# A change to a kernel

A Trainium2 kernel in raw Bass. Each change is traced through the code before it is run; then its result is given, and at the end why.

## The inputs

From the reference program:

~~~python
kernel_name = 'mk_recurrent_d2_jaxref_r8_09fd78'
~~~

The reference program's inputs, by name, type and shape:

~~~text
L0_attn_x: float32 [8, 256, 256]
L0_attn_Wq: float32 [256, 256]
L0_attn_Wk: float32 [256, 64]
L0_attn_Wv: float32 [256, 64]
L0_attn_Wo: float32 [256, 256]
L0_ffn_norm_w: float32 [256]
L0_ffn_gate_w: float32 [16, 256]
L0_ffn_gate_b: float32 [16]
L0_ffn_w1: float32 [16, 512, 256]
L0_ffn_b1: float32 [16, 512]
L0_ffn_w2: float32 [16, 256, 256]
L0_ffn_b2: float32 [16, 256]
L1_attn_wq: float32 [256, 256]
L1_attn_wk: float32 [256, 256]
L1_attn_wv: float32 [256, 256]
L1_attn_wo: float32 [256, 256]
L1_ffn_wq_gate: int32 [704, 256]
L1_ffn_s_gate: float32 [704]
L1_ffn_wq_up: int32 [704, 256]
L1_ffn_s_up: float32 [704]
L1_ffn_wq_down: int32 [256, 704]
L1_ffn_s_down: float32 [256]
~~~

## The kernel

This version passes the check below. Parts that the changes do not touch are left out, as marked.

~~~python
from contextlib import ExitStack
import numpy as np
import concourse.bass as bass
from concourse import mybir
ALU = mybir.AluOpType
ACT = mybir.ActivationFunctionType
AX = mybir.AxisListType
F32 = mybir.dt.float32
F32R = mybir.dt.float32r
BF16 = mybir.dt.bfloat16
I32 = mybir.dt.int32
U32 = mybir.dt.uint32
P = 128
B, T, D = 8, 256, 256
QT = T // P
KC = D // P
NT = B * QT
H0, G0, HD0 = 32, 8, 8
H1, HD1 = 16, 16
E, TOPK, I = 16, 4, 256
BLOCKS = NT * TOPK + E - 1
# ... lines 22 to 30 left out
def build(nc, a, out):
# ... lines 32 to 35 left out
    with ExitStack() as ctx:
        def sb(name, shape, dt=F32):
            return ctx.enter_context(nc.sbuf_tensor(name, shape, dt))
# ... lines 39 to 41 left out
        m["ident"] = sb("ident", [P, P])
# ... lines 43 to 55 left out
        m["bank"] = [ctx.enter_context(nc.psum_tensor(f"bank{i}", [P, 512], F32)) for i in range(8)]
# ... lines 57 to 61 left out
class Chain:
    def __init__(self, eng, sem, base=0):
        self.eng, self.sem, self.base, self.n = eng, sem, base, 0
    def then(self, ins):
        self.n += 1
        ins.then_inc(self.sem, 1)
        return ins
    def wait(self):
        self.eng.wait_ge(self.sem, self.base + self.n)
    def link(self, ins):
        self.then(ins)
        self.wait()
# ... lines 74 to 77 left out
    for _ in range(4):
        c.link(nc.vector.tensor_tensor(w, y, y, ALU.mult))
        c.link(nc.vector.scalar_tensor_tensor(out=w, in0=w, scalar=-0.5, in1=v, op0=ALU.mult, op1=ALU.mult))
        c.link(nc.vector.scalar_tensor_tensor(out=y, in0=w, scalar=1.5, in1=y, op0=ALU.add, op1=ALU.mult))
def route(nc, a, m, tokens, t_rows):
    x, mr, bank = m["x"], m["mean_rstd"], m["bank"]
    CH = 4
    with ExitStack() as ctx:
        def sb(name, shape, dt=F32):
            return ctx.enter_context(nc.sbuf_tensor(name, shape, dt))
# ... lines 88 to 98 left out
        xn = sb("xn_r", [P, QT, D])
# ... lines 100 to 120 left out
        before = sb("before", [P, P], BF16)
# ... lines 122 to 127 left out
        zeros = sb("zeros", [BLOCKS, P], U32)
        block = ctx.enter_context(nc.Block())
        @block.sync
        def _(sp):
# ... lines 132 to 134 left out
            for c in range(NT // CH):
                sp.dma_start(x[:, c * CH:(c + 1) * CH, :], xv[:, c * CH:(c + 1) * CH, :]).then_inc(s["x_in"], 16)
                if c == 0:
                    n = 0
                    for dst, src in ((m["ident"][:], a["ident"]), (m["ident_bf"][:], a["ident_bf"]),
# ... lines 140 to 146 left out
                        sp.dma_start(dst, src).then_inc(s["consts_in"], 16)
# ... lines 148 to 150 left out
            for dst, src in ((m["w_qkv"][:], a["wqkv0"].rearrange("(c p) n -> p c n", p=P)),
                             (m["w_o"][:], a["wo0"].rearrange("(c p) n -> p c n", p=P)),
                             (m["cos"][:], a["cos"]), (m["sin"][:], a["sin"])):
                sp.dma_start(dst, src).then_inc(s["attention_in"], 16)
# ... lines 155 to 160 left out
            sp.dma_start(tokens.rearrange("(n p) o -> n (p o)", p=P), zeros[:]).then_inc(s["dma_zero"], 16)
# ... lines 162 to 164 left out
        def _(pool):
            pool.memset(zeros[:], 0).then_inc(s["pool_set"], 1)
        @block.tensor
        def _(pe):
# ... lines 169 to 188 left out
        def _(act):
# ... lines 190 to 193 left out
            act.activation(ex[:], ex[:], ACT.Exp).then_inc(s["exp_out"], 1)
        @block.vector
        def _(dve):
# ... lines 197 to 223 left out
            with dve.Fori(0, B) as b:
                dve.wait_ge(s["t_turned"], 1 + b)
                dve.wait_ge(s["t_stored"], 1 + 16 * b)
                for i in range(QT):
                    n = b * QT + i
                    dve.tensor_scalar(xn[:, i, :], x[:, bass.ds(n, 1), :].rearrange("p o d -> p (o d)"),
                                      mr[:, 0, bass.ds(n, 1)], mr[:, 1, bass.ds(n, 1)],
                                      ALU.subtract, ALU.mult).then_inc(s["vec"], 1)
# ... lines 232 to 236 left out
                dve.tensor_tensor(lg[:, bass.ds(b * QT, QT), 0:E], bank[1][:, 0:QT * E].rearrange("p (i e) -> p i e", i=QT),
                                  gate_b[:].unsqueeze(1).broadcast_to([P, QT, E]), ALU.add).then_inc(s["logits"], 1)
# ... lines 239 to 249 left out
            dve.tensor_tensor(ex[:], lg[:, :, 0:E], top[:, :, 0:1].broadcast_to([P, NT, E]),
                              ALU.subtract).then_inc(s["exp_in"], 1)
# ... lines 252 to 274 left out
            dve.tensor_scalar(m["slots"][:, 0:NT, :], best[:, :, 0:TOPK], -1.0, None, ALU.add).then_inc(s["counted"], 2)
# ... lines 276 to 284 left out
def weave(attention, other, steps):
    tick, attending, beside = 0, True, True
    while attending or beside:
        if attending:
            attending = next(attention, "end") != "end"
        for _ in range(steps.get(tick, 0) if attending else 1):
            beside = beside and next(other, "end") != "end"
        tick += 1
def batches(eng, batch):
# ... lines 294 to 297 left out
    batch(B - 1, done, done // 2, BLOCKS - done)
def layer0(nc, a, m, tokens, t_rows, y_rows, s_rows):
    x, mr, bank = m["x"], m["mean_rstd"], m["bank"]
    S, C, MISC, HB, TB, YB = bank[0:2], bank[2:4], bank[4], bank[5], bank[6], bank[7]
    RING = bank[0:4]
    HJ = H0 // 4
    QKV = D + 2 * G0 * HD0
    ROT = D + G0 * HD0
    ROW_FILLS, KEY_FILLS = 3 * HJ, 3 * G0
    EXPERTS_AT = {1: 1, 2: 3, 3: 4, 33: 4, 66: 1, 67: 2, 68: 2, 69: 2,
                  **{t: 1 for t in range(10, 33, 2)}, **{t: 1 for t in range(35, 66, 2)}}
    with ExitStack() as ctx:
# ... lines 310 to 316 stand in the diff
        s = sems(nc, ctx, ["weights_in", "experts_in", "parts", "set", "bias_steps", "gathered_even", "gathered_odd",
                          "scattered", "tokens_back", "tokens_f", "tokens_turned", "blocks_known"] + counts)
        gathered = [s["gathered_even"], s["gathered_odd"]]
        w_qkv, w_o, cos, sin = m["w_qkv"], m["w_o"], m["cos"], m["sin"]
# ... lines 321 to 344 stand in the diff
        rows_no = sb("rows_no", [P, 2], U32)
        carrier = sb("carrier0", [P, 2])
        rowsT = sb("rowsT", [P, KC * P])
        gate = sb("gate", [P, I])
        lin = sb("lin", [P, I])
        tanh = sb("tanh", [P, I])
        actd = sb("actd", [P, I])
# ... lines 352 to 364 stand in the diff
            for k in range(KC):
                sp.dma_start(w1[:, k, :], a["w1"][k * P:(k + 1) * P, :]).then_inc(s["experts_in"], 16)
            sp.wait_ge(s["parts"], 6)
            for k in range(KC):
                sp.dma_start(w2[:, k, :], a["w2"][k * P:(k + 1) * P, :]).then_inc(s["experts_in"], 16)
            def batch(b, first, pairs, blocks):
                def attention():
                    def send_shift(g):
                        sp.wait_ge(s["key_scores"], 1 + KEY_FILLS * b + 3 * max(g - 1, 0))
                        if g == 0:
                            sp.wait_ge(s["max_rows"], 1 + 2 * b + 2)
                        sp.dma_start(m["shift"][0:1, g % 2, :, :].bitcast(F32),
                                     nmaxT[4 * g:4 * g + 4, :].bitcast(F32)).then_inc(shift_in[g % 2], 16)
                    for _ in range(33):
# ... lines 379 to 382 left out
                    for g in range(G0):
                        if 1 <= g < G0 - 1:
                            send_shift(g + 1)
                        for _ in range(4):
# ... lines 387 to 393 left out
                def experts():
                    yield
                    for k in range(blocks + 1 if blocks else 0):
# ... lines 397 to 402 left out
                        if k >= 1:
                            sp.wait_ge(s["y_made"], 1 + first + k)
                            sp.dma_start(y_rows[bass.ds((first + k - 1) * P, P), :], y[:]).then_inc(s["y_stored"], 16)
# ... lines 406 to 411 left out
            sp.wait_ge(s["y_stored"], 1 + 16 * BLOCKS)
        @block.gpsimd
        def _(pool):
            def gather(n, u):
                nc.gpsimd.tensor_copy(rows_no[:, u:u + 1], m["block_tokens"][:, bass.ds(n, 1)]).then_inc(s["picked"], 1)
                pool.wait_ge(s["picked"], 1 + 2 * n + 2)
                nc.gpsimd.tensor_tensor(carrier[:, 1:2], carrier[:, 0:1], carrier[:, 0:1], ALU.add).then_inc(s["picked"], 1)
                nc.gpsimd.indirect_dma_start(rows_in[:, u, :], None, t_rows,
                                             bass.IndirectOffsetOnAxis(rows_no[:, u:u + 1], 0)).then_inc(gathered[u], 16)
# ... lines 421 to 427 left out
            pool.dma_start(back[:], tokens.rearrange("(n p) o -> n (p o)", p=P)).then_inc(s["tokens_back"], 16)
# ... lines 429 to 441 left out
            pool.wait_ge(gathered[0], 16 * ((BLOCKS + 1) // 2))
            pool.wait_ge(gathered[1], 16 * (BLOCKS // 2))
        @block.tensor
        def _(pe):
            pe.wait_ge(s["weights_in"], 16 * 4)
            def batch(b, first, pairs, blocks):
                def attention():
# ... lines 449 to 458 left out
                    pe.wait_ge(s["ctx_out"], 1 + 4 * b)
# ... lines 460 to 466 left out
                    pe.wait_ge(s["probs"], 1 + KEY_FILLS * b)
# ... lines 468 to 485 left out
                    for f in range(ROW_FILLS):
                        hj, u = f // 3, f % 3
                        if f >= 4:
                            pe.wait_ge(s["row_max"], 1 + ROW_FILLS * b + f - 3)
                        o = RING[f % 4]
                        if u == 0:
                            pe.matmul(o[:], qT[:, hj, 0:P], kT[:, hj // 4, :, 0:P], start=True, stop=False)
                            ins = pe.matmul(o[:], m["ident_bf"][:], m["row_mask"][:].unsqueeze(1).broadcast_to([P, 4, P]),
                                            start=False, stop=True)
                        else:
                            pe.matmul(o[:], qT[:, hj, P:T], kT[:, hj // 4, 2 * u - 2:2 * u, :], start=True, stop=False)
                            ins = pe.matmul(o[:].rearrange("p (g t) -> p g t", g=2)[:, :, P:T], m["ident_bf"][:],
                                            m["row_mask"][:].unsqueeze(1).broadcast_to([P, 2, P]), start=False, stop=True)
                        ins.then_inc(s["row_scores"], 1)
                        yield
                    pe.wait_ge(s["row_max"], 1 + ROW_FILLS * b + ROW_FILLS)
                    for i in range(QT):
                        ins = pe.transpose(MISC[0:H0, i * P:(i + 1) * P], nmax[:, i, :], m["ident"][:])
# ... lines 504 to 517 stand in the diff
                            pe.wait_ge(s["max_rows"], 1 + 2 * b + 2)
                        else:
                            pe.wait_ge(s["ctx_norm"], 1 + 4 * b + n)
                        for j in range(4):
                            ins = pe.transpose(MISC[:, j * P:(j + 1) * P], ctx_sb[:, n % 2, j * P:(j + 1) * P], m["ident"][:])
                        ins.then_inc(s["ctx_turned"], 1)
                    for g in range(G0):
                        pe.wait_ge(shift_in[g % 2], 1 + 16 * (G0 // 2 * b + g // 2 + 1))
                        for u in range(3):
                            f = 3 * g + u
                            if f >= 2:
                                pe.wait_ge(s["probs"], 1 + KEY_FILLS * b + f - 1)
                            o = S[f % 2]
# ... lines 531 to 541 left out
                            ins.then_inc(s["key_scores"], 1)
# ... lines 543 to 550 left out
                    context(G0 - 1)
# ... lines 552 to 556 left out
                    pe.wait_ge(s["ctx_norm"], 1 + 4 * b + 4)
                    for r in range(QT):
                        for i in range(QT):
                            ins = pe.matmul(MISC[:, r * D:(r + 1) * D], cx[:, i, r * P:(r + 1) * P], w_o[:, i, :],
                                            start=(i == 0), stop=(i == QT - 1))
# ... lines 562 to 568 stand in the diff
                        n = first + k
                        pe.wait_ge(gathered[k % 2], 16 * (pairs + k // 2 + 1))
                        pe.wait_ge(s["rows_cols"], 1 + n)
                        for c in range(KC):
                            ins = pe.transpose(TB[:, c * P:(c + 1) * P], rows_in[:, k % 2, c * P:(c + 1) * P], m["ident"][:])
# ... lines 574 to 577 left out
                    for k in range(blocks + 1 if blocks else 0):
                        n = first + k
                        if k < blocks:
                            if k == 0:
                                pe.wait_ge(s["experts_in"], 64)
                            e = pe.value_load(m["block_expert"][0:1, bass.ds(n, 1)], min_val=0, max_val=E - 1)
# ... lines 584 to 590 stand in the diff
                            ins.then_inc(s["hidden"], 1)
                            yield
                        if k >= 1:
                            pe.wait_ge(s["acted"], 1 + n)
                            pe.wait_ge(s["y_made"], 1 + n - 1)
                            for c in range(KC):
                                ins = pe.transpose(YB[:, D + c * P:D + (c + 1) * P], actd[:, c * P:(c + 1) * P], m["ident"][:])
                            ins.then_inc(s["act_turned"], 1)
                            yield
                        if k < blocks:
                            if k + 1 < blocks:
                                turn_rows(k + 1)
                            yield
# ... lines 604 to 610 stand in the diff
                            ins.then_inc(s["y_psum"], 1)
                            yield
                expert = [None, None]
                weave(attention(), experts(), EXPERTS_AT)
            batches(pe, batch)
        @block.scalar
        def _(act):
            def batch(b, first, pairs, blocks):
                def attention():
                    yield
                    act.wait_ge(s["xn_turned"], 1 + b + 1)
                    act.activation(xnT[:].rearrange("p k t -> p (k t)"), MISC[:], ACT.Copy).then_inc(s["xn_cols"], 1)
# ... lines 623 to 630 left out
                    for _ in range(1 + ROW_FILLS + 1):
                        yield
                    for g in range(G0):
                        for u in range(3):
                            f = 3 * g + u
# ... lines 636 to 646 stand in the diff
                        yield
                    evacuate(1)
                    yield
                    yield
# ... lines 651 to 653 left out
                    act.activation(s_sb[:].rearrange("p i d -> p (i d)"), MISC[:], ACT.Copy).then_inc(s["s_made"], 1)
                    yield
                def evacuate(h):
                    act.wait_ge(s["ctx_psum"], 1 + G0 * b + 4 * h + 4)
                    act.wait_ge(s["ctx_turned"], 1 + 4 * b + 2 * h)
                    for i in range(QT):
                        act.activation(ctx_sb[:, i, :], C[i][:], ACT.Copy).then_inc(s["ctx_out"], 1)
                def experts():
                    def copy_rows(k):
# ... lines 663 to 665 left out
                        act.activation(rowsT[:], TB[:, 0:KC * P], ACT.Copy).then_inc(s["rows_cols"], 1)
# ... lines 667 to 669 left out
                    for k in range(blocks + 1 if blocks else 0):
                        n = first + k
                        if k < blocks:
                            act.wait_ge(s["gate_in"], 1 + n + 1)
                            act.wait_ge(s["mid"], 1 + n)
                            act.activation(tanh[:], gate[:], ACT.Tanh, scale=ALPHA / 2).then_inc(s["tanh_done"], 1)
                            yield
                        if k >= 1:
                            act.wait_ge(s["act_turned"], 1 + n)
                            act.wait_ge(s["y_psum"], 1 + n - 1)
                            act.activation(actT[:], YB[:, D:D + KC * P], ACT.Copy).then_inc(s["act_cols"], 1)
# ... lines 681 to 685 left out
                        if k >= 1:
                            act.wait_ge(s["y_psum"], 1 + n)
                            act.wait_ge(s["y_stored"], 1 + 16 * (n - 1))
                            act.activation(y[:], YB[:, 0:D], ACT.Copy).then_inc(s["y_made"], 1)
                            yield
                weave(attention(), experts(), EXPERTS_AT)
            batches(act, batch)
        @block.vector
        def _(dve):
# ... lines 695 to 703 stand in the diff
                V.tensor_copy(bias[:], b12).then_inc(s["parts"], 1)
                dve.wait_ge(s["parts"], 4)
                V.tensor_tensor(left, b12, bias[:], ALU.subtract).then_inc(s["bias_steps"], 1)
                dve.wait_ge(s["bias_steps"], 1)
                V.tensor_copy(half, left).then_inc(s["bias_steps"], 1)
# ... lines 709 to 715 stand in the diff
                    dve.wait_ge(s["qkv_psum"], 1 + QT * b + i + 1)
                    if i == 0:
                        dve.wait_ge(s["ctx_psum"], 1 + G0 * b)
# ... lines 719 to 731 stand in the diff
                    k4 = ks[:, i, :].rearrange("p (n r c d) -> p n r c d", r=2, c=2, d=HD0)
# ... lines 733 to 738 stand in the diff
                    dve.wait_ge(s["stacked"], 1 + 2 * b + i + 1)
                    dve.wait_ge(s["rot"], 1 + 2 * b + i + 1)
                def normalise(n):
# ... lines 742 to 754 stand in the diff
                                        mr[:, 0, bass.ds(n, 1)], mr[:, 1, bass.ds(n, 1)],
                                        ALU.subtract, ALU.mult).then_inc(s["xn_made"], 1)
                    yield
                    yield
# ... lines 759 to 764 left out
                    for _ in range(4):
                        yield
                    dve.wait_ge(s["k_turned"], 1 + b + 1)
                    for g in range(4):
                        r = slice(32 * g, 32 * g + 32)
                        V.tensor_copy(kT[r, :, g, :], MISC[r, :].rearrange("p (h t) -> p h t", h=2)).then_inc(s["k_cols"], 1)
                    yield
                    for f in range(ROW_FILLS):
# ... lines 773 to 775 left out
                        dve.wait_ge(s["row_scores"], 1 + ROW_FILLS * b + f + 1)
                        heads = nmax[:].rearrange("p i (h g j) -> p i h g j", h=2, g=4)
                        if u == 0:
                            dst, src = heads[:, 0, h, :, j], o[:].rearrange("p (g t) -> p g t", g=4)
                        else:
                            dst, src = heads[:, 1, h, 2 * u - 2:2 * u, j], o[:].rearrange("p (g t) -> p g t", g=2)
                        V.tensor_reduce(dst, src, AX.X, ALU.max, negate=True).then_inc(s["row_max"], 1)
                        yield
                    dve.wait_ge(s["max_turned"], 1 + b + 1)
                    for u in range(2):
                        dve.wait_ge(shift_in[u], 1 + 16 * (G0 // 2) * b)
                    V.tensor_copy(nmaxT[:, 0:T], MISC[0:H0, 0:T]).then_inc(s["max_rows"], 1)
# ... lines 788 to 794 stand in the diff
                        if g == 6:
                            normalise(1)
                        yield
                    yield
                    normalise(2)
                    yield
                    normalise(3)
# ... lines 802 to 808 stand in the diff
                def experts():
                    yield
                    for k in range(blocks + 1 if blocks else 0):
                        n = first + k
                        if k < blocks:
                            dve.wait_ge(s["hidden"], 1 + n + 1)
                            dve.wait_ge(s["acted"], 1 + n)
                            V.tensor_scalar(gate[:], HB[:, 0:I], LIMIT, None, ALU.min).then_inc(s["gate_in"], 1)
                            V.tensor_scalar(lin[:], HB[:, I:2 * I], LIMIT, -LIMIT, ALU.min, ALU.max).then_inc(s["lin_in"], 1)
                            dve.wait_ge(s["lin_in"], 1 + n + 1)
                            V.tensor_scalar(lin[:], lin[:], 1.0, 0.5, ALU.add, ALU.mult).then_inc(s["lin_scaled"], 1)
# ... lines 820 to 822 left out
                        if k < blocks:
                            dve.wait_ge(s["tanh_done"], 1 + n + 1)
                            dve.wait_ge(s["act_turned"], 1 + n)
                            V.scalar_tensor_tensor(out=actd[:], in0=tanh[:], scalar=1.0, in1=gate[:],
                                                   op0=ALU.add, op1=ALU.mult).then_inc(s["mid"], 1)
# ... lines 828 to 837 left out
    for tick, _ in enumerate(attention):
# ... lines 839 to 842 left out
def layer1(nc, a, m, y_rows, s_rows, out):
    x, mr, bank = m["x"], m["mean_rstd"], m["bank"]
    S, C, MISC, HIDDEN, DOWN = bank[0:2], bank[2:4], bank[4], bank[5:7], bank[7]
    RING = bank[0:4]
    PAIRS, GROUPS = H1 // 2, H1 // 4
    HEAD_AT = {28: 0, 32: 1, 35: 2, 38: 3}
    FFN_AT = {3: 1, 4: 1, 9: 1, 20: 1, 26: 2, 43: 1, 44: 1}
    ROW_FILLS, KEY_FILLS = GROUPS + PAIRS, 3 * GROUPS
    CHOICES = QT * TOPK
    with ExitStack() as ctx:
        def sb(name, shape, dt=F32):
            return ctx.enter_context(nc.sbuf_tensor(name, shape, dt))
# ... lines 855 to 882 left out
        xn = sb("xn1", [P, QT, D])
        xnT = sb("xnT1", [P, KC, T])
        qs = sb("qs1", [P, QT, 4 * D])
        ks = sb("ks1", [P, QT, 4 * D])
# ... lines 887 to 891 left out
        p0 = sb("p0_1", [P, 2, 4, T])
        p1 = sb("p1_1", [P, 2, 4, P])
        ctx_sb = sb("ctx_sb1", [P, 2, T])
        rec = sb("rec1", [P, QT, 4])
# ... lines 896 to 906 left out
        def _(sp):
# ... lines 908 to 915 left out
            for name, dst in (("s_gate", s_gate), ("s_up", s_up)):
                sp.dma_start(dst[:, 0:full], a[name]).then_inc(s["scales_in"], 16)
                sp.dma_start(dst[0:ROWS[-1], full:], a[name + "_rest"]).then_inc(s["scales_in"], 16)
# ... lines 919 to 928 left out
            def next_rows(b):
                sp.wait_ge(s["x_made"], 1 + QT * b + QT)
                sp.dma_start(s0[:], sv[:, bass.ds(b * QT + QT, QT), :]).then_inc(s["s_in"], 16)
            def batch(b, last):
                def attention():
                    def send_shift(g):
                        sp.wait_ge(s["key_scores1"], 1 + KEY_FILLS * b + 3 * max(g - 1, 0))
# ... lines 936 to 955 left out
                    sp.dma_start(ov[:, bass.ds(b * QT, QT), :], dout[:]).then_inc(s["stored"], 16)
# ... lines 957 to 966 left out
        def _(pool):
            pool.memset(ready[:], 0.0).then_inc(s["picked1"], 1)
            pool.wait_ge(s["picked1"], 1 + 1)
            def gather_rows(b):
# ... lines 971 to 973 left out
                nc.gpsimd.tensor_tensor(ready[:, 1:2], ready[:, 0:1], ready[:, 0:1], ALU.add).then_inc(s["picked1"], 1)
                for c in range(CHOICES):
                    nc.gpsimd.indirect_dma_start(rows[:, c, :], None, y_rows,
                                                 bass.IndirectOffsetOnAxis(rows_no[:, c:c + 1], 0)).then_inc(s["rows_in1"], 16)
# ... lines 978 to 981 left out
            nc.gpsimd.tensor_scalar(w_gate[:], raw[:], -128.0, None, ALU.add).then_inc(s["cast"], 1)
            pool.wait_ge(s["ffn_in"], 16 * 2)
            nc.gpsimd.tensor_scalar(w_up[:], raw[:], -128.0, None, ALU.add).then_inc(s["cast"], 1)
            rd = raw[:].rearrange("p c n -> p (c n)")
            pool.wait_ge(s["ffn_in"], 16 * (2 + full))
            nc.gpsimd.tensor_scalar(w_down[:, 0:full, :].rearrange("p c n -> p (c n)"), rd[:, 0:full * D], -128.0, None,
                                    ALU.add).then_inc(s["cast"], 1)
            pool.wait_ge(s["ffn_in"], 16 * (3 + full))
            nc.gpsimd.tensor_scalar(w_down[0:ROWS[-1], full, :], rd[0:ROWS[-1], 0:D], -128.0, None,
                                    ALU.add).then_inc(s["cast"], 1)
# ... lines 992 to 995 left out
        def _(pe):
            pe.wait_ge(s["attn_in"], 32)
            pe.wait_ge(s["cleared"], 3)
            def batch(b, last):
                def attention():
# ... lines 1001 to 1025 left out
                    pe.wait_ge(s["probs1"], 1 + KEY_FILLS * b)
# ... lines 1027 to 1160 left out
        def _(act):
            def head(b):
                yield
                for i in range(QT):
                    act.wait_ge(s["f_made"], 1 + QT * b + i + 1)
                    act.activation(ft[:, i, :], f[:, i, :], ACT.Tanh, scale=0.5).then_inc(s["f_tanh"], 1)
                yield
            def batch(b, last):
                def attention():
# ... lines 1170 to 1172 left out
                    act.activation(xnT[:].rearrange("p k t -> p (k t)"), MISC[:], ACT.Copy).then_inc(s["xn_cols1"], 1)
# ... lines 1174 to 1192 left out
                    def evacuate(g):
                        act.wait_ge(s["ctx_psum1"], 1 + GROUPS * b + g + 1)
                        act.wait_ge(s["ctx_turned1"], 1 + GROUPS * b + max(g - 1, 0))
                        act.activation(ctx_sb[:, g % 2, :], C[g % 2][:, 0:T], ACT.Copy).then_inc(s["ctx_out1"], 1)
                    for g in range(GROUPS):
                        for u in range(3):
                            f_ = 3 * g + u
                            act.wait_ge(s["key_scores1"], 1 + KEY_FILLS * b + f_ + 1)
                            if u == 0 and g >= 2:
                                act.wait_ge(s["ctx_psum1"], 1 + GROUPS * b + g - 1)
                            dst = (p0[:, g % 2, 2 * u:2 * u + 2, :] if u < 2 else p1[:, g % 2, :, :])
                            act.activation(dst.rearrange("p j q -> p (j q)"), S[f_ % 2][:], ACT.Exp,
                                           scale=float(HD1) ** -0.5).then_inc(s["probs1"], 1)
# ... lines 1206 to 1213 left out
                    act.activation(cxT[:].rearrange("p k t -> p (k t)"), MISC[:], ACT.Copy).then_inc(s["cx_cols"], 1)
# ... lines 1215 to 1217 left out
                    act.activation(s1[:].rearrange("p i d -> p (i d)"), MISC[:], ACT.Copy).then_inc(s["s_made1"], 1)
                    yield
                    for i in range(QT):
                        act.wait_ge(s["down_made"], 1 + QT * b + i + 1)
                        act.activation(dtanh[:, i, :], down[:, i, :], ACT.Tanh, scale=0.5).then_inc(s["out_tanh"], 1)
                    yield
                def feed_forward():
                    for c in range(HC):
# ... lines 1226 to 1230 left out
                        act.activation(htanh[0:r, c % 2, :], HIDDEN[c % 2][0:r, 0:T], ACT.Tanh,
                                       scale=s_gate[0:r, c:c + 1]).then_inc(s["hid_tanh"], 1)
# ... lines 1233 to 1242 left out
        def _(dve):
# ... lines 1244 to 1249 left out
            STEPS = 2 * QT + GROUPS
            def head(b):
# ... lines 1252 to 1279 left out
                for i in range(QT):
                    V.tensor_tensor(xs[i], xs[i], ft[:, i, :], ALU.add).then_inc(s["x_made"], 1)
# ... lines 1282 to 1295 left out
                for i in range(QT):
                    V.tensor_scalar(xn[:, i, :], xs[i], mv[:, 0, i:i + 1], mv[:, 1, i:i + 1],
                                    ALU.subtract, ALU.mult).then_inc(s["xn_made1"], 1)
                assert c.n == HEAD, c.n
            def batch(b, last):
                c = Chain(dve, s["steps1"], 1 + b * STEPS)
                xs = [x[:, bass.ds(b * QT + i, 1), :].rearrange("p o d -> p (o d)") for i in range(QT)]
                def normalise(g):
# ... lines 1304 to 1306 left out
                    V.tensor_tensor(cx[:, :, 64 * g:64 * g + 64].rearrange("p i (j d) -> p i j d", j=4), o[:, :, :, 0:HD1],
                                    rec[:].unsqueeze(3).broadcast_to([P, QT, 4, HD1]), ALU.mult).then_inc(s["ctx_norm1"], 1)
                def attention():
                    for _ in range(4):
                        yield
                    for i in range(QT):
# ... lines 1313 to 1319 left out
                        V.tensor_tensor(q4[:, :, 1, :, :].bitcast(F32R), q, q4[:, :, 0, :, :],
                                        ALU.subtract).then_inc(s["stacked1"], 1)
                        V.tensor_tensor(k4[:, :, :, 1, :].bitcast(F32R), k, k4[:, :, :, 0, :],
                                        ALU.subtract).then_inc(s["stacked1"], 1)
# ... lines 1324 to 1331 left out
                    for f_ in range(ROW_FILLS):
                        dve.wait_ge(s["row_scores1"], 1 + ROW_FILLS * b + f_ + 1)
                        o = RING[f_ % 4]
                        if f_ < GROUPS:
                            dst, src = nmax[:, 0, 4 * f_:4 * f_ + 4], o[:].rearrange("p (g t) -> p g t", g=4)
                        else:
                            j = f_ - GROUPS
                            dst, src = nmax[:, 1, 2 * j:2 * j + 2], o[:].rearrange("p (g t) -> p g t", g=2)
                        V.tensor_reduce(dst, src, AX.X, ALU.max, negate=True).then_inc(s["row_max1"], 1)
# ... lines 1341 to 1344 left out
                    V.tensor_copy(nmaxT[:, 0:T], MISC[0:H1, 0:T]).then_inc(s["max_rows1"], 1)
                    V.tensor_copy(nmaxT[:, T:], MISC[0:H1, P:T]).then_inc(s["max_rows1"], 1)
# ... lines 1347 to 1364 left out
                    for i in range(QT):
                        dve.wait_ge(s["out_tanh"], 1 + QT * b + i + 1)
                        V.scalar_tensor_tensor(out=dtanh[:, i, :], in0=dtanh[:, i, :], scalar=1.0, in1=down[:, i, :],
                                               op0=ALU.add, op1=ALU.mult).then_inc(s["out_mid"], 1)
# ... lines 1369 to 1375 left out
                    for i in range(QT):
                        V.tensor_tensor(dout[:, i, :], xs[i], dtanh[:, i, :], ALU.add).then_inc(s["out_made"], 1)
                    yield
                def feed_forward():
                    yield
                    for c_ in range(HC):
                        r = ROWS[c_]
                        HB = HIDDEN[c_ % 2]
                        dve.wait_ge(s["hid_tanh"], 1 + HC * b + c_ + 1)
                        dve.wait_ge(s["hid_made"], 1 + HC * b + c_)
                        V.scalar_tensor_tensor(out=hmid[0:r, :], in0=htanh[0:r, c_ % 2, :], scalar=1.0, in1=HB[0:r, 0:T],
                                               op0=ALU.add, op1=ALU.mult).then_inc(s["hid_mid"], 1)
# ... lines 1388 to 1398 left out
            for _ in head(0):
# ... lines 1400 to 1412 left out
def constants():
    bf16 = mybir.dt.np(BF16)
    r, c = np.arange(P)[:, None], np.arange(P)[None, :]
    step = np.where((r == 0) | (r - 1 < c), 1.0, 0.0).astype(np.float32)
    beyond = np.where((r > 0) & (r - 1 >= c), -BIG, 0.0).astype(np.float32)
    half = HD0 // 2
    freq = (1.0 / 10000.0 ** (np.arange(half, dtype=np.float32) * 2.0 / HD0)).astype(np.float32)
# ... lines 1420 to 1429 stand in the diff
        "step": step, "shift": np.concatenate([beyond, 0 * beyond, beyond], 1),
        "before": np.where(r < c, 1.0, 0.0).astype(bf16),
        "multiples": np.broadcast_to(np.arange(NT, dtype=np.float32) * P, (P, NT)).copy(),
        "upto": np.broadcast_to((e[None, :] <= e[:, None]).astype(np.float32), (P, E, E)).copy(),
        "block_no": np.arange(BLOCKS, dtype=np.float32)[None],
        "token_no": (np.arange(NT)[None] * P + np.arange(P)[:, None]).astype(np.uint32),
        "pick": pick.astype(bf16),
        "cos": np.concatenate([cos, cos], 1).reshape(QT, P, HD0).transpose(1, 0, 2).copy(),
        "sin": np.concatenate([-sin, sin], 1).reshape(QT, P, HD0).transpose(1, 0, 2).copy(),
    }
def layout(inputs):
    g = {k: np.asarray(v) for k, v in inputs.items()}
    wq = g["L0_attn_Wq"].reshape(D, 2, 4, 4, HD0).transpose(0, 1, 3, 2, 4).reshape(D, D)
    full = HID // P * P
    w1 = g["L0_ffn_w1"]
    return {
        "x": g["L0_attn_x"],
        "wqkv0": np.concatenate([wq, g["L0_attn_Wk"], g["L0_attn_Wv"]], 1),
        "wo0": g["L0_attn_Wo"],
        "norm_w": g["L0_ffn_norm_w"][None], "gate_w": g["L0_ffn_gate_w"].T, "gate_b": g["L0_ffn_gate_b"][None],
        "w1": w1.reshape(E, I, 2, D).transpose(3, 0, 2, 1).reshape(D, E * 2 * I),
# ... lines 1451 to 1473 left out
~~~

## The check

Each version is built for the chip and then run in the instruction-level simulator with its race detector on. The run must end, and the outputs must be finite and agree with the reference within bounds. A version can fail by a data race, a semaphore race, a deadlock, NaN or inf, wrong values, a read of memory that it has not written, or a refusal by the build. The simulator fills memory that was never written with NaN and refuses most reads of bytes that still belong to an earlier tile.

## Change 1, to the kernel above

~~~diff
--- before.py
+++ after.py
@@ -310,7 +310,7 @@
         def sb(name, shape, dt=F32):
             return ctx.enter_context(nc.sbuf_tensor(name, shape, dt))
         counts = ("xn_made xn_turned xn_cols qkv_psum rot v_made stacked q_turned q_cols k_turned k_cols "
-                          "row_scores row_max max_turned max_rows shift_even shift_odd key_scores probs ctx_psum ctx_out "
+                          "row_scores row_max max_turned max_rows shift_even shift_odd key_scores probs probs_low ctx_psum ctx_out "
                           "ctx_turned ctx_norm norm_steps s_psum s_made s_stored "
                           "picked rows_turned rows_cols hidden gate_in lin_in tanh_done lin_scaled mid acted "
                           "act_turned act_cols y_psum y_made y_stored").split()
@@ -321,24 +321,31 @@
         shift_in = [s["shift_even"], s["shift_odd"]]
         w1 = sb("w1", [P, KC, E * 2 * I])
         w2 = sb("w2", [P, KC, E * D])
-        pick = sb("pick", [P, E * P], BF16)
+        pick = sb("pick", [P, E], BF16)
         bias = sb("bias", [P, 2 * I + D], BF16)
-        xn = sb("xn", [P, QT, D])
         xnT = sb("xnT", [P, KC, T])
-        t1 = sb("rot_a", [P, ROT])
-        t2 = sb("rot_b", [P, ROT])
         qT = sb("qT", [P, HJ, T], F32R)
         kT = sb("kT", [P, 2, 4, T], F32R)
-        v = sb("v", [P, QT, G0, 32])
+        v = sb("v", [P, QT, G0, P], F32R)
+        ONE = 2 * HD0
         nmax = sb("nmax", [P, QT, H0])
         nmaxT = sb("nmaxT", [H0, 3 * P], F32R)
-        shared = sb("shared", [P, 3072])
-        qs = shared[:, 0:2048].rearrange("p (i n) -> p i n", i=QT)
-        ks = shared[:, 2048:2560].rearrange("p (i n) -> p i n", i=QT)
-        p0 = shared[:, 0:2048].rearrange("p (u j q) -> p u j q", u=2, j=4)
-        p1 = shared[:, 2048:3072].rearrange("p (u j q) -> p u j q", u=2, j=4)
+        high = sb("high", [P, 3072], F32R)
+        low = sb("low", [P, 3072], F32R)
+        exact = sb("exact", [P, 2, 512])
+        t1, t2 = exact[:, 0, 0:ROT], exact[:, 1, 0:ROT]
+        xn = exact[:, 0, :].rearrange("p (i d) -> p i d", i=QT)
+        qs = high[:, 0:2048].bitcast(F32).rearrange("p (i n) -> p i n", i=QT)
+        ks = high[:, 2048:2560].bitcast(F32).rearrange("p (i n) -> p i n", i=QT)
+        def key_tile(part, i):
+            n = 0 if i == 0 else 2048
+            return part[:, n:n + 2048 // (i + 1)].rearrange("p (u j q) -> p u j q", u=2, j=4)
+        def fill(part, g, u):
+            o = key_tile(part, u // 2)[:, g % 2]
+            return (o[:, 2 * u:2 * u + 2, :] if u < 2 else o).rearrange("p j q -> p (j q)")
         ctx_sb = sb("ctx_sb", [P, QT, 4 * P])
         rec = sb("rec", [P, 4, 4])
+        both = sb("both", [P, 4, 4, HD0])
         cx = sb("cx", [P, QT, D])
         s_sb = sb("s_sb", [P, QT, D])
         rows_in = sb("rows_in", [P, 2, D])
@@ -352,13 +359,13 @@
         actT = sb("actT", [P, KC * P])
         y = sb("y", [P, D])
         back = sb("back", [BLOCKS, P], U32)
-        back_f = sb("back_f", [BLOCKS, P])
+        back_f = both[0:BLOCKS].rearrange("n j g d -> n (j g d)")
         block = ctx.enter_context(nc.Block())
         @block.sync
         def _(sp):
             for name in counts:
                 sp.sem_inc(s[name], 1)
-            sp.dma_start(pick[:], a["pick"].rearrange("p e m -> p (e m)")).then_inc(s["weights_in"], 16)
+            sp.dma_start(pick[:], a["pick"]).then_inc(s["weights_in"], 16)
             sp.wait_ge(s["set"], 1)
             for part in range(3):
                 sp.dma_start(w2[32 * part:32 * part + E, 0, 0:768], a["b12"]).then_inc(s["weights_in"], 16)
@@ -504,14 +511,21 @@
                     ins.then_inc(s["max_turned"], 1)
                     yield
                     def context(g):
-                        h, o = g // 4, 32 * (g % 4)
-                        pe.wait_ge(s["probs"], 1 + KEY_FILLS * b + 3 * g + 3)
+                        begin, first_g, last_g = P * g - 32 * (g % 4), g % 4 == 0, g % 4 == 3
+                        vg = [v[:, i, :, :].rearrange("p g c -> p (g c)")[:, begin:begin + P] for i in range(QT)]
+                        pe.wait_ge(s["probs_low"], 1 + KEY_FILLS * b + 3 * g + 3)
                         if g == 4:
                             pe.wait_ge(s["ctx_out"], 1 + 4 * b + 2)
-                        pe.matmul(C[0][o:o + 32, :], v[:, 0, g, :], p0[:, g % 2, :, 0:P], start=True, stop=True)
-                        pe.matmul(C[1][o:o + 32, :], v[:, 0, g, :], p0[:, g % 2, :, P:T], start=True, stop=False)
-                        pe.matmul(C[1][o:o + 32, :], v[:, 1, g, :], p1[:, g % 2, :, :],
-                                  start=False, stop=True).then_inc(s["ctx_psum"], 1)
+                        for part in (high, low):
+                            pe.matmul(C[0][:], vg[0], key_tile(part, 0)[:, g % 2, :, 0:P],
+                                      start=(first_g and part is high), stop=(last_g and part is low))
+                        for part in (high, low):
+                            pe.matmul(C[1][:], vg[0], key_tile(part, 0)[:, g % 2, :, P:T],
+                                      start=(first_g and part is high), stop=False)
+                        for part in (high, low):
+                            ins = pe.matmul(C[1][:], vg[1], key_tile(part, 1)[:, g % 2],
+                                            start=False, stop=(last_g and part is low))
+                        ins.then_inc(s["ctx_psum"], 1)
                     def turn_context(n):
                         pe.wait_ge(s["ctx_out"], 1 + 4 * b + 2 * (n // 2) + 2)
                         if n == 0:
@@ -562,7 +576,7 @@
                     ins.then_inc(s["s_psum"], 1)
                     if blocks == 0:
                         pe.wait_ge(s["tokens_f"], 1)
-                        pe.transpose(TB[:, 0:BLOCKS], back_f[:], m["ident"][0:BLOCKS, 0:BLOCKS]).then_inc(s["tokens_turned"], 1)
+                        pe.transpose(TB[:, 0:BLOCKS], back_f, m["ident"][0:BLOCKS, 0:BLOCKS]).then_inc(s["tokens_turned"], 1)
                     yield
                 def experts():
                     def turn_rows(k):
@@ -584,7 +598,7 @@
                             expert[k % 2] = e
                             pe.wait_ge(s["rows_cols"], 1 + n + 1)
                             pe.wait_ge(s["lin_in"], 1 + n)
-                            pe.matmul(HB[:], pick[:, bass.ds(e * P, P)], bias[:, 0:2 * I], start=True, stop=False)
+                            pe.matmul(HB[:], pick[:, bass.ds(e, 1)].broadcast_to([P, P]), bias[:, 0:2 * I], start=True, stop=False)
                             for c in range(KC):
                                 ins = pe.matmul(HB[:], rowsT[:, c * P:(c + 1) * P], w1[:, c, bass.ds(e * 2 * I, 2 * I)],
                                                 start=False, stop=(c == KC - 1))
@@ -604,7 +618,7 @@
                         if k >= 1:
                             e = expert[(k - 1) % 2]
                             pe.wait_ge(s["act_cols"], 1 + n)
-                            pe.matmul(YB[:, 0:D], pick[:, bass.ds(e * P, P)], bias[:, 2 * I:], start=True, stop=False)
+                            pe.matmul(YB[:, 0:D], pick[:, bass.ds(e, 1)].broadcast_to([P, P]), bias[:, 2 * I:], start=True, stop=False)
                             for c in range(KC):
                                 ins = pe.matmul(YB[:, 0:D], actT[:, c * P:(c + 1) * P], w2[:, c, bass.ds(e * D, D)],
                                                 start=False, stop=(c == KC - 1))
@@ -636,11 +650,10 @@
                             act.wait_ge(s["key_scores"], 1 + KEY_FILLS * b + f + 1)
                             if u == 0 and g >= 2:
                                 act.wait_ge(s["ctx_psum"], 1 + G0 * b + g - 1)
-                            if u < 2:
-                                dst = p0[:, g % 2, 2 * u:2 * u + 2, :].rearrange("p j q -> p (j q)")
-                            else:
-                                dst = p1[:, g % 2, :, :].rearrange("p j q -> p (j q)")
-                            act.activation(dst, S[f % 2][:], ACT.Exp, scale=float(HD0) ** -0.5).then_inc(s["probs"], 1)
+                            act.wait_ge(s["probs_low"], 1 + KEY_FILLS * b + max(f - 1, 0))
+                            act.activation(exact[:, f % 2, :], S[f % 2][:], ACT.Exp, scale=float(HD0) ** -0.5)
+                            act.activation(fill(high, g, u), S[f % 2][:], ACT.Exp,
+                                           scale=float(HD0) ** -0.5).then_inc(s["probs"], 1)
                             yield
                         if g == 4:
                             evacuate(0)
@@ -695,9 +708,9 @@
             V = nc.vector
             V.memset(w2[:, 0, 0:768], 0.0).then_inc(s["set"], 1)
             V.memset(kT[:].rearrange("p h g t -> p (h g t)").bitcast(F32), 0.0).then_inc(s["parts"], 1)
-            V.memset(v[:], 0.0).then_inc(s["parts"], 1)
+            V.memset(v[:].bitcast(F32), 0.0).then_inc(s["parts"], 1)
             dve.wait_ge(s["parts"], 2)
-            V.memset(v[:, :, :, HD0:HD0 + 1], 1.0).then_inc(s["parts"], 1)
+            V.memset(v[:, :, :, ONE:ONE + 1].bitcast(F32), 1.0).then_inc(s["parts"], 1)
             def split_bias():
                 dve.wait_ge(s["weights_in"], 16 * 4)
                 b12, left, half = w2[:, 0, 0:768], w2[:, 0, 768:1536], w2[:, 0, 1536:1920].bitcast(BF16)
@@ -709,7 +722,7 @@
                 dve.wait_ge(s["bias_steps"], 2)
                 V.tensor_copy(bias[32:64, :], half[32:64, :]).then_inc(s["parts"], 1)
                 V.tensor_tensor(bias[64:96, :], left[64:96, :], half[64:96, :], ALU.subtract).then_inc(s["parts"], 1)
-            STEPS = 5 * QT + 4
+            STEPS = 6 * QT + 8
             def batch(b, first, pairs, blocks):
                 c = Chain(dve, s["norm_steps"], 1 + b * STEPS)
                 def rotate(i):
@@ -719,13 +732,13 @@
                     V.tensor_copy(v[:, i, :, 0:HD0],
                                   C[i][:, ROT:QKV].rearrange("p (g d) -> p g d", d=HD0)).then_inc(s["v_made"], 1)
                     qk = C[i][:, 0:ROT].rearrange("p (h d) -> p h d", d=HD0)
-                    t1v = t1[:].rearrange("p (h d) -> p h d", d=HD0)
-                    t2v = t2[:].rearrange("p (h d) -> p h d", d=HD0)
+                    t1v = t1.rearrange("p (h d) -> p h d", d=HD0)
+                    t2v = t2.rearrange("p (h d) -> p h d", d=HD0)
                     n, hd = ROT // HD0, HD0 // 2
                     c.then(V.tensor_tensor(t1v, qk, cos[:, i:i + 1, :].broadcast_to([P, n, HD0]), ALU.mult))
                     c.then(V.tensor_tensor(t2v[:, :, 0:hd], qk[:, :, hd:], sin[:, i:i + 1, 0:hd].broadcast_to([P, n, hd]), ALU.mult))
                     c.link(V.tensor_tensor(t2v[:, :, hd:], qk[:, :, 0:hd], sin[:, i:i + 1, hd:].broadcast_to([P, n, hd]), ALU.mult))
-                    c.link(V.tensor_tensor(t1[:], t1[:], t2[:], ALU.add))
+                    c.link(V.tensor_tensor(t1, t1, t2, ALU.add))
                     q = t1[:, 0:D].rearrange("p (n o d) -> p n o d", o=1, d=HD0).broadcast_to([P, 32, 2, HD0])
                     k = t1[:, D:ROT].rearrange("p (n o d) -> p n o d", o=1, d=HD0).broadcast_to([P, 8, 2, HD0])
                     q4 = qs[:, i, :].rearrange("p (n r c d) -> p n r c d", r=2, c=2, d=HD0)
@@ -733,6 +746,8 @@
                     V.tensor_copy(q4[:, :, 0, :, :].bitcast(F32R), q).then_inc(s["v_made"], 1)
                     c.link(V.tensor_copy(k4[:, :, :, 0, :].bitcast(F32R), k))
                     dve.wait_ge(s["v_made"], 1 + 4 * b + 2 * i + 2)
+                    c.then(V.tensor_tensor(v[:, i, :, HD0:2 * HD0], C[i][:, ROT:QKV].rearrange("p (g d) -> p g d", d=HD0),
+                                           v[:, i, :, 0:HD0].bitcast(F32), ALU.subtract))
                     V.tensor_tensor(k4[:, :, :, 1, :].bitcast(F32R), k, k4[:, :, :, 0, :], ALU.subtract).then_inc(s["rot"], 1)
                     V.tensor_tensor(q4[:, :, 1, :, :].bitcast(F32R), q, q4[:, :, 0, :, :],
                                     ALU.subtract).then_inc(s["stacked"], 1)
@@ -742,13 +757,17 @@
                     h, i = n // 2, n % 2
                     dve.wait_ge(s["ctx_turned"], 1 + 4 * b + n + 1)
                     o = MISC[:].rearrange("p (j g r) -> p j g r", j=4, g=4)
-                    c.link(V.reciprocal(rec[:], o[:, :, :, HD0]))
+                    c.then(V.reciprocal(rec[:], o[:, :, :, ONE]))
+                    c.link(V.tensor_reduce(both[:].rearrange("p j g d -> p (j g) d"),
+                                           MISC[:].rearrange("p (n r) -> p n r", r=32)[:, :, 0:2 * HD0].rearrange(
+                                               "p n (c d) -> p n d c", c=2), AX.X, ALU.add))
                     dst = cx[:, i, h * P:(h + 1) * P].rearrange("p (g j d) -> p j g d", g=4, j=4)
-                    V.tensor_tensor(dst, o[:, :, :, 0:HD0], rec[:].unsqueeze(3).broadcast_to([P, 4, 4, HD0]),
+                    V.tensor_tensor(dst, both[:], rec[:].unsqueeze(3).broadcast_to([P, 4, 4, HD0]),
                                     ALU.mult).then_inc(s["ctx_norm"], 1)
                 first_batch = blocks == 0
                 def attention():
                     dve.wait_ge(s["xn_turned"], 1 + b)
+                    dve.wait_ge(s["probs_low"], 1 + KEY_FILLS * b)
                     for i in range(QT):
                         n = b * QT + i
                         V.tensor_scalar(xn[:, i, :], x[:, bass.ds(n, 1), :].rearrange("p o d -> p (o d)"),
@@ -788,7 +807,10 @@
                     V.tensor_copy(nmaxT[:, T:], MISC[0:H0, P:T]).then_inc(s["max_rows"], 1)
                     yield
                     for g in range(G0):
-                        for _ in range(3):
+                        for u in range(3):
+                            dve.wait_ge(s["probs"], 1 + KEY_FILLS * b + 3 * g + u + 1)
+                            V.tensor_tensor(fill(low, g, u), exact[:, (3 * g + u) % 2, :], fill(high, g, u).bitcast(F32),
+                                            ALU.subtract).then_inc(s["probs_low"], 1)
                             yield
                         if g == 5:
                             normalise(0)
@@ -802,7 +824,7 @@
                     yield
                     if first_batch:
                         dve.wait_ge(s["tokens_back"], 16)
-                        V.tensor_copy(back_f[:], back[:]).then_inc(s["tokens_f"], 1)
+                        V.tensor_copy(back_f, back[:]).then_inc(s["tokens_f"], 1)
                         dve.wait_ge(s["tokens_turned"], 1)
                         V.tensor_copy(m["block_tokens"][:], TB[:, 0:BLOCKS]).then_inc(s["blocks_known"], 1)
                     yield
@@ -1420,10 +1442,10 @@
     ang = np.arange(T, dtype=np.float32)[:, None] * freq[None, :]
     cos, sin = np.cos(ang).astype(np.float32), np.sin(ang).astype(np.float32)
     e = np.arange(E)
-    pick = np.zeros((P, E, P), np.float32)
+    pick = np.zeros((P, E), np.float32)
     for part in range(3):
         for n in range(E):
-            pick[32 * part + n, n, :] = 1.0
+            pick[32 * part + n, n] = 1.0
     return {
         "ident": np.eye(P, dtype=np.float32), "ident_bf": np.eye(P).astype(bf16),
         "row_mask": np.where(c > r, -BIG, 0.0).astype(bf16),
~~~

### Trace

1. The hunks in order.
   - `counts` gains `probs_low`.
   - Allocations: `pick` shrinks to [P, E]; `xn`, `t1`, `t2` become views of `exact` [P, 2, 512]; `v` widens to [P, QT, G0, 128] F32R; `shared` becomes `high` and `low`, F32R 3072 each; `key_tile`, `fill` and `both` are new; `back_f` views `both`.
   - SP: the DMA of `pick`.
   - PE: `context(g)` becomes six full-width matmuls into C[0] and C[1]; the transpose takes `back_f`; two bias matmuls take a broadcast `pick` column.
   - ACT: two Exp per fill, with a `probs_low` wait.
   - DVE: `v` memsets, `STEPS`, a low half of `v`, `normalise`, a wait at batch start, a subtract per fill, the `back_f` write.
   - Host: `pick` is (P, E).

2. Semaphore base. `counts` is appended to `sems(...)`, and `for name in counts: sp.sem_inc(s[name], 1)` gives `probs_low` its 1. DVE at b=0 waits for 1, met by SP only, since DVE increments later. Each batch adds 8*3 = 24 = KEY_FILLS. The bases match.

3. Fill views. `key_tile(part,0)` is columns 0:2048 as (2,4,256); `key_tile(part,1)` is 2048:3072 as (2,4,128). For u=0,1 `fill` gives 2*256 = 512 columns, for u=2 4*128 = 512. Shapes match S[f % 2] and `exact[:, f%2, :]`.

4. Is `exact` reused too early? ACT at f=0 and f=1 waits 1+24b; at f=2 it waits 1+24b+1, meaning low 0 has been read; at f=23 it waits 1+24b+22, so low 21 has been read, the same slot 1. DVE low f waits `probs` 1+24b+f+1. Each slot is written, read, then rewritten. Closed.

5. The first Exp carries no increment; the second carries `probs`. May DVE read `exact` before the first has finished? The Trainium skill calls the ScalarE queue strict FIFO (PSUM page), but also warns that a same-engine read-after-write needs a semaphore. Here the reader is another engine, waiting on a later instruction of the same queue, equally long and from the same bank. The page's explicit completion-order statement is for TensorE. This stays a small residual risk. The same holds for S: PE refills S[f % 2] after `probs` of f-2, which follows both reads in the queue.

6. `xn`, `t1`, `t2` in `exact`. At batch start DVE waits `probs_low` 1+24b, so every earlier subtract has ended. `xn` fills slot 0 (2*256 = 512). `rotate` writes `t1` only after `qkv_psum`, which needs `xnT`, copied after `xn_turned`. ROT = 256+64 = 320 fits 512. ACT's first Exp follows `key_scores`, whose queries come from `stacked`, after the `t1` reads. Closed by those waits.

7. `high` under `qs`/`ks`. For batch b+1 `rotate` at i=0 waits `ctx_psum` 1+8(b+1) in that batch's numbering, so all contexts have finished reading `high` and `low`. Within a batch, ACT at g>=2 waits `ctx_psum` 1+8b+g-1, so context g-2 is done. DVE's `low` write follows through `probs`. Middle trip g=4: slot 0, context 2 done. Closed.

8. Context window. g=5: `begin` = 640-32 = 608, columns 608:736. Columns 608..639 are group 4's 96..127, zeros; 640.. is group 5 at offset 32. g=7: begin 896-96 = 800, ending 928 of 1024; the previous group's columns 32..127 are zero. Each group adds only to its own 32 rows. C[0] starts at g=0 and g=4 with `high`, stops at g=3 and 7 with `low`. C[1] likewise has one start, and the `vg[1]` pair never starts. The start clears the bank's bits on all four quadrants once; no other group opens in banks 2 and 3 meanwhile, as row scores finish at `row_max`. Rows 17..31 come from zeros, so they are written. Closed.

9. Does `evacuate` meet an open group? It waits `ctx_psum` 4h+4, after the stop; context(4) waits `ctx_out` 1+4b+2. Closed.

10. F32R operands. `high` is rounded by ACT, `low` and both halves of `v` by DVE, and the memsets use F32 bitcasts as those of `kT` do; 0 and 1 are exact. `high.bitcast(F32)` as a subtrahend gives the rounded value, so `low` holds the residue. Both matmul operands are F32R.

11. Low half of `v`. It waits `v_made` 1+4b+2i+2: two increments per i (v, q), so the high half is complete. One PSUM input, one SBUF input: legal. PE reads it after `probs_low`, a much later DVE increment; C[1] is rewritten only after the q/k products, made later on DVE. The i=1 `then` has no link until `normalise(0)`, so this rests on DVE's FIFO as in step 5, with several DVE waits on later instructions (`stacked`, `rot`) between.

12. STEPS. `rotate` had five chain increments and now has six, twice: 12. `normalise` has two, four times: 8. 6*QT+8 = 20. Closed.

13. `normalise`. ONE = 16, the ones column. The reduce view is [P,16,8,2] over c, output [P,16,8] F32; n = (j g) matches `both`. The link waits for `rec` and `both`. PE rewrites MISC after `ctx_norm`. Closed.

14. `back_f`: 79 rows of 4*4*8 = 128 elements. It is written after normalise(3); DVE waits `tokens_turned` before going on, so the next `both` write follows the transpose. Closed.

15. `pick`: row 32*part+n, column n. A column broadcast to [P, P] is a step-0 stationary operand; the TensorE page's fast-load range of column steps includes 0. The sum over partitions selects the three bias parts of expert e. Bound e ≤ 15 fits [P, 16].

16. Deadlock? ACT fill f needs low f-2; DVE low f needs fill f; PE key f needs fill f-2; context(g) needs low 3g+2. DVE and ACT step once per fill, with one more yield per g in both. Expert steps come after attention in a tick. The placement of `context` calls is among left-out lines, but the printed dependences run only backward in ticks.

17. Space, bytes per partition. Removed: 4096+2048+2560+2048+12288+512 = 23552. Added: 32+8192+12288+12288+4096+512 = 37408. Printed layer-0 buffers otherwise sum to 138064: w1 65536, w2 32768, qT and kT 16384, the rest 23376. That makes 175472. Shared buffers in `m` are mostly left out: x 16384, shift about 12288, w_qkv 3072, w_o 2048 and small ones give roughly 36.7 KB, about 212.2 KB against about 208 KiB. Very tight; the exact total cannot be formed. Shrinking `pick` and aliasing `back_f` lowers the need.

18. Forecast. No certain fault was found. The riskiest new access is DVE's read of `exact`, closed by `probs` on the next Exp of the same FIFO queue. Space ranks first among the remaining doubts, a race on the unincremented Exp second. A pass is expected.

Verdict before the run: it passes the check (chance of passing: 70 in 100).

### Result

The version failed with a data race.

~~~text
RaceCondition: Single-core race (core 0)
WRITE(both) without proper synchronization with prior op READ(both) which is DVE instruction #314, but this WRITE is only synchronized with DVE instructions through #313.
Prior Instruction I-4297 : DVE TensorTensor wait:S[norm_steps]>=21 out=[dt.float32@cx_set+384:[[512, 128], [8, 4], [32, 4], [1, 8]]] in=[dt.float32@both_set:[[128, 128], [1, 128]], dt.float32@rec_set:[[16, 128], [1, 16], [0, 8]]] op=AluOpType.mult  update:S[ctx_norm]++1
Current Instruction I-4299 : DVE TensorCopy wait:S[tokens_back]>=16 out=[dt.float32@both_set:[[128, 79], [1, 128]]] in=[dt.uint32@back_set:[[128, 79], [1, 128]]]  update:S[tokens_f]++1
~~~

## Trying a fix

DVE's `V.tensor_copy(back_f, back[:])` (I-4299) writes `both` while I-4297, DVE instruction #314, may still read it. That reader is the final multiply of `normalise(3)`. Its wait `norm_steps` >= 21 is 1 + 20 at b=0 and covers only the steps before it, hence #313. The copy waits only for `tokens_back`, which orders nothing on DVE. The line that set this off is `back_f = both[0:BLOCKS]...`: `back_f` had its own buffer before. Step 14 checked the write after the copy, not the read before it. The repair tried here waits for the multiply's own increment, the batch's fourth `ctx_norm`, count 1 + 4 * b + 4. A wait keeps the alias and its space. Between calls of `normalise`, PE's `ctx_norm` wait before the next transposes already orders `both`.

~~~diff
--- before.py
+++ after.py
@@ -825,4 +825,5 @@
                     if first_batch:
                         dve.wait_ge(s["tokens_back"], 16)
+                        dve.wait_ge(s["ctx_norm"], 1 + 4 * b + 4)
                         V.tensor_copy(back_f, back[:]).then_inc(s["tokens_f"], 1)
                         dve.wait_ge(s["tokens_turned"], 1)
~~~

The added wait completes only after the fourth multiply, which precedes it on DVE, so the read of `both` ends before the copy and no cycle of waits arises. No count or buffer changes. The fills of batch 0 precede the reported copy in DVE's order, which favours them. Left to show are the later batches, the step-0 `pick` operand and the final values; these keep a modest risk, and a pass is expected. Chance of passing: 87 in 100.

The patched version passed the check.

The run confirms that the wait removes the reported race and that the simulator accepts the later batches, the step-0 `pick` operand and the outputs; it was not run on a chip. The patch cures the fault: `1 + 4 * b + 4` counts the multiply itself. It takes back no part of the change. A separate `back_f` buffer would also remove the race, if the 512 bytes per partition that the alias saves still fit.

## Why change 1 failed

The message supplies the deciding rule: a write after a read on DVE needs a wait or an explicit drain that covers the read, and queue order does not count. Before the change `back_f` was a buffer of its own, so the copy overwrote nothing that `normalise` reads.

Chip harm is unclear. The Trainium skill's Vector engine page measures stale same-engine reads after writes and says DRAIN is no visibility fence. The hazard here is the other way round, a write after a read, and the run does not show whether a chip would let the copy overtake the multiply's reads.

The trace in hindsight. Step 14 went wrong. It said of `back_f`: "It is written after normalise(3)", taking program order on DVE for completion of the earlier read, and closed on `tokens_turned`, which protects only the next write of `both`. The printed lines showed the gap: the last `V.tensor_tensor` of `normalise` has `.then_inc(s["ctx_norm"], 1)` and no `link`, and between `normalise(3)` and the copy DVE waits neither for that count nor for any PE step that has waited for it.

Step 18 ranked space first and the Exp without an increment second. The patched version keeps both and passed, so neither was a fault in the simulator. Step 17's listed sums recount correctly, but its 36.7 KB for `m` was a guess. Step 15 inferred operand legality from a fast-load range, which is thin support, though the simulator took it.

To carry over. When a buffer becomes a view of another, find for the first write under one name a wait, direct or through another engine, or an explicit drain, that covers the last accesses under the other name, even where both are on one engine such as DVE. Check the preceding side as well as the following one.
